# A change to a kernel

A Trainium2 kernel in raw Bass. Each change is traced through the code before it is run; then its result is given, and at the end why.

## The inputs

From the reference program:

~~~python
kernel_name = 'mk_macaron_d1_jaxref_r8_beb9ea'
_drawn_inputs = setup_inputs
def setup_inputs(seed: int=0):
    np.random.seed(seed)
    _w = jnp.asarray
    def _L0_attn_setup():
        import jax, jax.numpy as jnp
        import numpy as np
        D_MODEL = 128
        N_HEAD = 16
        HEAD_DIM = D_MODEL // N_HEAD
        EPS = 1e-06
        B, T = (4, 128)
        def _eml(x, agg, eps=EPS):
            return jnp.log(jnp.abs(x) + eps) - jnp.log(agg + eps)
        def _split_heads(t):
            b, s, _ = t.shape
            return t.reshape(b, s, N_HEAD, HEAD_DIM).transpose(0, 2, 1, 3)
        key = jax.random.key(seed)
        k0, k1, k2, k3 = jax.random.split(key, 4)
        x = jax.random.normal(k0, (B, T, D_MODEL), dtype=jnp.float32)
        bound = 0.1 / np.sqrt(D_MODEL)
        w_qkv = jax.random.uniform(k1, (3 * D_MODEL, D_MODEL), jnp.float32, -bound, bound)
        w_ky = jax.random.uniform(k2, (D_MODEL, D_MODEL), jnp.float32, -bound, bound)
        w_proj = jax.random.uniform(k3, (D_MODEL, D_MODEL), jnp.float32, -bound, bound)
        return {'x': x, 'w_qkv': w_qkv, 'w_ky': w_ky, 'w_proj': w_proj}
    _L0_attn_in = _L0_attn_setup()
    def _L0_ffn_setup():
        import jax, jax.numpy as jnp
        import numpy as np
        S, N, D, F, E = (256, 8, 128, 512, 8)
        STD = 0.02
        key = jax.random.key(seed)
        ks = jax.random.split(key, 5)
        x = jax.random.normal(ks[0], (S, N, D), dtype=jnp.float32)
        Wg = jax.random.normal(ks[1], (E, D), dtype=jnp.float32) * STD
        W1 = jax.random.normal(ks[2], (E, F, D), dtype=jnp.float32) * STD
        b1 = jnp.zeros((E, F), dtype=jnp.float32)
        W2 = jax.random.normal(ks[3], (E, D, F), dtype=jnp.float32) * STD
        b2 = jnp.zeros((E, D), dtype=jnp.float32)
        return {'x': x, 'Wg': Wg, 'W1': W1, 'b1': b1, 'W2': W2, 'b2': b2}
    _L0_ffn_in = _L0_ffn_setup()
    _d = {'L0_attn_x': _L0_attn_in['x'], 'L0_attn_w_qkv': _L0_attn_in['w_qkv'], 'L0_attn_w_ky': _L0_attn_in['w_ky'], 'L0_attn_w_proj': _L0_attn_in['w_proj'], 'L0_ffn_Wg': _L0_ffn_in['Wg'], 'L0_ffn_W1': _L0_ffn_in['W1'], 'L0_ffn_b1': _L0_ffn_in['b1'], 'L0_ffn_W2': _L0_ffn_in['W2'], 'L0_ffn_b2': _L0_ffn_in['b2']}
    _x0 = _d['L0_attn_x']
    _d['L0_attn_x'] = jax.random.normal(jax.random.fold_in(jax.random.key(seed), 1), (4, 512, 128), dtype=_x0.dtype)
    del _x0
    return _d
def setup_inputs(seed=0):
    import zlib
    import numpy as np
    out = dict(_drawn_inputs(seed))
    spreads = {'L0_ffn_b1': (0.0, 0.8), 'L0_ffn_b2': (0.0, 0.457)}
    factors = {'L0_attn_w_qkv': 8.0,
     'L0_attn_w_ky': 8.0,
     'L0_attn_w_proj': 8.0,
     'L0_ffn_Wg': 2.965,
     'L0_ffn_W1': 5.925,
     'L0_ffn_W2': 5.367}
    for name, (base, spread) in spreads.items():
        noise = np.random.default_rng([zlib.crc32(name.encode()), seed]).standard_normal(out[name].shape)
        drawn = base * np.exp(spread * noise) if base else spread * noise
        out[name] = jnp.asarray(drawn.astype(out[name].dtype))
    for name, factor in factors.items():
        out[name] = (out[name] * factor).astype(out[name].dtype)
    return out
~~~

## The kernel

This version passes the check below. Parts that the changes do not touch are left out, as marked.

~~~python
import numpy as np
import concourse.bass as bass
from concourse import mybir
from contextlib import ExitStack, contextmanager
P = 128
NT = 16
NB, TB = 4, 4
SEQ = TB * P
E, F = 8, 512
FC = F // P
W1_W = F + FC
RING = 4
NS = NT + E - 1
H, HD = 16, 8
HP = H // 2
TERMS = 3
Q_TERMS = (0, 0, 1, 1, 0, 2)
K_TERMS = (0, 1, 0, 1, 2, 0)
KROWS = HD * len(Q_TERMS)
EXP_AND_LN = 6
EPS = 1e-6
LN_EPS = 1e-5
SCALE = float(1.0 / np.sqrt(HD))
CLIP = 15.0 / SCALE
MASKED = -3.0e4
STEPS = NB * HP
LAG = HP + 4
SEG_J = ((0,), (3, 1), (2,))
SEG_N = (512, 512, 256)
SEG_MASK = (128, 0, 128)
QUAD = 32
WEIGH_TILES = ((0,), (1,), (2, 3))
AO_BANK, AO_K, AO_COL = 5, 5, 256
J_OFF = {0: 0, 3: 512, 1: 640, 2: 1024}
HEAD_W = 1280
STACK_DMAS = 16 * 2 * len(Q_TERMS)
GROUPS = -(-NS // 4)
A_AT = HP - 1
R_AT = A_AT + 1
Q_AT = R_AT + 1
C_AT = LAG + HP - 1
V_AT = C_AT + 1
N_AT = LAG + HP + 1
T_AT = N_AT + 1
P_AT = T_AT + 1
X_AT = P_AT + 1
LAST_STEP = STEPS + LAG + 2
END_STEP = (NB - 1) * HP + X_AT + 2
def stretches(stages):
    cuts = {0, 2, LAG, LAG + 2, LAG + 4, STEPS, STEPS + LAG, LAST_STEP, END_STEP}
    for at in stages:
        for b in range(NB):
            s = (b * HP + at) // 2 * 2
            cuts |= {s, s + 2}
    cuts = sorted(c for c in cuts if c <= END_STEP)
    return list(zip(cuts[:-1], cuts[1:]))
@contextmanager
def steps(engine, s0, s1):
    if s1 - s0 == 2 or s0 >= LAST_STEP:
        yield s0
    else:
        with engine.Fori(s0 // 2, s1 // 2) as m:
            yield m * 2
def build(nc, x_in, wattn_in, wg_in, w1_in, w2_in, b2_in, out):
    f32, bf16, u32, i32 = mybir.dt.float32, mybir.dt.bfloat16, mybir.dt.uint32, mybir.dt.int32
    ALU, ACT, AX = mybir.AluOpType, mybir.ActivationFunctionType, mybir.AxisListType.X
    ds = bass.ds
    ctx = ExitStack()
    with ctx:
        def sb(name, shape, dt=f32):
            return ctx.enter_context(nc.sbuf_tensor(name, shape, dt))
        def sem(name):
            return ctx.enter_context(nc.semaphore(name))
        X = sb("X", [P, NT, P])
# ... lines 75 to 77 left out
        XN2 = R1[:, 0:2048].rearrange("p (n d) -> p n d", n=NT)
        XNT2 = R1[:, 2048:4096]
        REM = R1[:, 4096:5120].rearrange("p (r n) -> p r n", r=2)
        WB = R1[:, 0:5120].rearrange("p (r n) -> p r n", r=2)
        QP3 = R1[:, 5120:5888].bitcast(bf16).rearrange("p (t n) -> p t n", t=TERMS)
        AOT = R1[:, 5888:6400]
        AO = R1[:, 6400:6976].rearrange("p (i h c) -> p i h c", i=TB, h=H)
        NUM = R1[:, 6976:7488].rearrange("p (i h c) -> p i h c", i=TB, h=H)
        OT = R1[:, 7488:8000]
        QREM = OT
        stats = R1[:, 8000:8096].rearrange("p (n s) -> p n s", n=NT)
        mv = R1[:, 8096:8128].rearrange("p (n s) -> p n s", n=NT)
        lnt = R1[:, 8128:8192].rearrange("p (k n) -> p k n", k=4)
        R2 = sb("R2", [P, 4608])
        XN1 = R2[:, 0:2048].rearrange("p (n d) -> p n d", n=NT)
        XNT1 = R2[:, 2048:4096]
        R2B = R2[:, :].bitcast(bf16).rearrange("p (r t n) -> p r t n", r=3, t=TERMS)
        R3 = sb("R3", [P, 24576])
        stacks = R3[:, :].bitcast(bf16).rearrange("p (s q n) -> p s q n", s=3, q=HP)
        QS, YS, KS = stacks[:, 0], stacks[:, 1], stacks[:, 2]
        XS = R3[:, 0:NS * P].rearrange("p (s d) -> p s d", s=NS)
        YO = R3[:, 2944:2944 + NS * P].rearrange("p (s d) -> p s d", s=NS)
        YG = R3[:, 5888:7936].rearrange("p (n d) -> p n d", n=NT)
        HT = R3[:, 8960:9984].rearrange("p (r n) -> p r n", r=2)
        BS = R3[0:TERMS, 9984:10496].bitcast(bf16)
        BL = R3[0:E, 12544:12672]
        BR = R3[0:E, 12672:12800]
        BT = R3[0:E, 13824:14016].bitcast(bf16).rearrange("p (t n) -> p t n", t=TERMS)
        XT = R3[:, 14784:15808].rearrange("p (r n) -> p r n", r=2)
# ... lines 107 to 119 left out
        QT = sb("QT", [P, NT, P])
        VF = sb("V", [P, NT * H * (HD + 1) + QUAD])
        V = VF[:, 0:NT * H * (HD + 1)].rearrange("p (n h c) -> p n h c", n=NT, h=H)
        QPS = sb("QPS", [P, 2, HP, SEQ], bf16)
        QB = QPS[:, :, :, :].rearrange("p r q n -> p (r q n)")[:, 0:2 * TERMS * 2 * SEQ]\
# ... lines 125 to 127 left out
        CL = [R2[:, 1536 + a:1536 + a + 2 * n].rearrange("p (r n) -> p r n", r=2)
              for a, n in ((0, P), (2 * P, 2 * P), (6 * P, 3 * P))] + [CL3]
        WA = sb("WA", [P, 5, P])
        WG = sb("WG", [P, E])
# ... lines 132 to 134 left out
        MA = sb("MA", [P, SEQ])
        MB = sb("MB", [P, 5 * P], i32)
# ... lines 137 to 145 left out
        coef = sb("coef", [P, NT])
        posi = sb("posi", [P, NT], u32)
        emap = sb("emap", [P, NS], u32)
        PS = ctx.enter_context(nc.psum_tensor("PS", [P, 8, 512], f32))
        xs_d = nc.dram_tensor("xs_d", (NS * P, P), f32, kind="Internal").ap()
        ys_d = nc.dram_tensor("ys_d", (NS * P, P), f32, kind="Internal").ap()
        bs_d = nc.dram_tensor("bias_terms_d", (TERMS, E * P), bf16, kind="Internal").ap()
        s_x = [sem(f"x_{b}_loaded") for b in range(NB)]
        s_wg = sem("gate_weights_loaded")
        s_wa = sem("attn_weights_loaded")
# ... lines 156 to 166 left out
        s_var = sem("variance_ready")
        s_std = sem("std_ready")
        s_xn = sem("xn_ready")
        s_tp = sem("xnt_transposed")
        s_xnt = sem("xnt_copied")
# ... lines 172 to 186 left out
        s_yg = [sem(f"y_{b}_gathered") for b in range(NB)]
        s_xr = sem("residual_ready")
        s_pj = sem("projection_done")
        s_hi = sem("first_term_ready")
        s_rem = sem("remainder_ready")
# ... lines 192 to 198 left out
        s_cl = sem("clipped")
# ... lines 200 to 228 left out
        UNITS = ((0, 0), (1, 0), (2, 0), (0, 1), (1, 1), (2, 1))
        WCOL = (0, 2, 3)
        def stack_rows(par, t):
            return slice(64 * par + HD * t, 64 * par + HD * t + HD)
        def half(w):
            return slice(w * 2 * SEQ, (w + 1) * 2 * SEQ)
        def spread(a, axis, n):
            shape = list(a.shape)
            shape[axis] = n
            return a.broadcast_to(shape)
        def ckf(b):
            return ck[:, b % 2, :, :].rearrange("p i h -> p (i h)")
        block = ctx.enter_context(nc.Block())
        def rows_of(terms, term):
            return [t for t in range(len(terms)) if terms[t] == term]
        @block.sync
        def _(sp):
# ... lines 246 to 253 left out
            sp.dma_start(W2, w2_in).then_inc(s_w2, 16)
            sp.dma_start(WA[:, :, :], wattn_in).then_inc(s_wa, 16)
            sp.wait_ge(s_bt, 1)
            sp.dma_start(bs_d.rearrange("t (e n) -> e t n", e=E), BT).then_inc(s_bd, 16)
            sp.wait_ge(s_bd, 16)
            sp.dma_start(BS, bs_d).then_inc(s_bs, 16)
            def load_w1(r, s, k, first):
                e = sp.value_load(emap[0:1, s:s + 1] if first else emap[0:1, ds(s, 1)],
                                  min_val=0, max_val=E - 1)
                if not first:
                    sp.wait_ge(s_h, s + (r * NS - RING + 1))
                sp.dma_start(W1[:, k, :], w1_in[ds(e, 1), :, :].rearrange("o p n -> p (o n)"))\
                    .then_inc(s_w1[k], 16)
            def store_y(r, s):
                sp.wait_ge(s_y, s + (r * NS + 1))
                sp.dma_start(ys_d[ds(s * P, P), :], YO[:, ds(s, 1), :]).then_inc(s_yd, 16)
            def slots(r):
                sp.wait_ge(s_pos, 2 * r + 2)
                for k in range(RING):
                    load_w1(r, k, k, True)
                sp.wait_ge(s_sct, 16 * NT * (r + 1))
                for g in range(0, NS, 4):
                    s1 = min(g + 4, NS)
                    sp.dma_start(XS[:, g:s1, :],
                                 xs_d[g * P:s1 * P, :].rearrange("(s p) d -> p s d", p=P))\
                        .then_inc(s_xs[r][g // 4], 16)
                with sp.Fori(0, NS // RING - 1) as g:
                    for k in range(RING):
                        load_w1(r, g * RING + (RING + k), k, False)
                        store_y(r, g * RING + k)
                done = (NS // RING - 1) * RING
                for k in range(NS % RING):
                    load_w1(r, done + RING + k, k, False)
                for s in range(done, NS):
                    store_y(r, s)
            slots(0)
            for u, (which, w) in enumerate(UNITS):
                dst = (QS, YS, KS)[which]
                for term, ready in enumerate((s_hi, s_mid, s_lo)):
                    sp.wait_ge(ready, 2 * (u + 1))
                    for t in rows_of(K_TERMS if which else Q_TERMS, term):
                        for par in range(2):
                            sp.dma_start(dst[stack_rows(par, t), :, half(w)],
                                         SP3[u][64 * par:64 * par + 64, term, :])\
# ... lines 298 to 300 left out
            for b in range(NB):
                if b >= 2:
                    sp.wait_ge(s_pb, 6 * HP * (b - 1))
                for term, ready in enumerate((s_qhi, s_qmid, s_qlo)):
                    sp.wait_ge(ready, b + 1)
                    for t in rows_of(Q_TERMS, term):
                        for par in range(2):
                            sp.dma_start(QPS[stack_rows(par, t), b % 2, :, :],
                                         QP3[64 * par:64 * par + 64, term, :]).then_inc(s_qps, 16)
            sp.wait_ge(s_pb, 6 * STEPS)
            sp.dma_start(BS, bs_d).then_inc(s_bs, 16)
            sp.wait_ge(s_pr, NB)
            sp.dma_start(W2, w2_in).then_inc(s_w2, 16)
            slots(1)
            for b in range(NB):
                sp.wait_ge(s_xr, NT + NB + TB * (b + 1))
                sp.dma_start(out[b * SEQ:(b + 1) * SEQ, :].rearrange("(n p) d -> p n d", p=P),
                             X[:, b * TB:(b + 1) * TB, :]).then_inc(s_out, 16)
            sp.wait_ge(s_out, 16 * NB)
        @block.gpsimd
        def _(pool):
# ... lines 322 to 352 left out
            def scatter(r):
                pool.wait_ge(s_pos, 2 * r + 1)
                if r == 0:
                    pool.wait_ge(s_zd, 16)
                for n in range(NT):
                    pool.indirect_dma_start(xs_d, bass.IndirectOffsetOnAxis(posi[:, n:n + 1], 0),
                                            XN1[:, n, :], None).then_inc(s_sct, 16)
            def gather(r):
                pool.wait_ge(s_yd, 16 * NS * (r + 1))
                for n in range(NT):
                    pool.indirect_dma_start(YG[:, n, :], None, ys_d,
                                            bass.IndirectOffsetOnAxis(posi[:, n:n + 1], 0))\
                        .then_inc(s_yg[n // TB], 16)
# ... lines 366 to 375 left out
            def link(ins):
                done[0] += 1
                ins.then_inc(s_pool, 1)
                pool.wait_ge(s_pool, done[0])
            def agg_sums(b):
                pool.wait_ge(s_e, 2 * TB * HP * (b + 1))
                a = agg[:, :, :, b * HP:(b + 1) * HP].rearrange("p i par s -> p (i par) s")
                by_pair = [rt[:, k, :].rearrange("p (i s) -> p i s", s=HP) for k in range(2)]
                link(pool.tensor_scalar(by_pair[0], a, 2.0, 5 * EPS, ALU.mult, ALU.add))
                pool.tensor_scalar(by_pair[1], a, 3 * EPS, None, ALU.add).then_inc(s_apre, 1)
            def scale_q(b):
                t4 = rt[:, 1, :]
                pool.wait_ge(s_arec, b + 1)
                link(pool.tensor_scalar(t4, t4, SCALE, None, ALU.mult))
                for i in range(TB):
                    q = QT[:, b * TB + i, :].rearrange("p (par d pair) -> p par d pair", par=2, d=HD)
                    r = spread(t4[:, i * H:(i + 1) * H].rearrange(
                        "p (par o pair) -> p par o pair", par=2, o=1), 2, HD)
                    pool.tensor_tensor(q, q, r, ALU.mult).then_inc(s_qsc, 1)
# ... lines 395 to 413 left out
            def scaled_q_terms(b):
                pool.wait_ge(s_qrem, b + 1)
                if b:
                    pool.wait_ge(s_qps, STACK_DMAS * b)
                pool.tensor_copy(QP3[:, 1, :], QREM).then_inc(s_qmid, 1)
                pool.wait_ge(s_qmid, b + 1)
                pool.tensor_tensor(QP3[:, 2, :], QREM, QP3[:, 1, :], ALU.subtract).then_inc(s_qlo, 1)
            def normalise(b):
# ... lines 422 to 427 left out
                pool.tensor_tensor(numf, numf, spread(rt[:, 5, :].rearrange("p (n o) -> p n o", o=1),
                                                      2, HD), ALU.mult).then_inc(s_num, 1)
            for s in range(END_STEP):
                for b in range(NB):
# ... lines 432 to 445 left out
        @block.scalar
        def _(act):
            def tables(number):
                act.add_instruction(mybir.InstLoadActFuncSet(
                    name=nc.get_next_instruction_name(), act_func_set_id=number,
                    engine=mybir.EngineType.Activation, ins=[], outs=[]))
            def layer_norm(k, xnt):
                act.wait_ge(s_var, k + 1)
                act.activation(lnt[:, 1, :], lnt[:, 0, :], ACT.Sqrt).then_inc(s_std, 1)
                for g in range(NB):
                    act.wait_ge(s_tp, NB * k + g + 1)
                    act.activation(xnt[:, g * SEQ:(g + 1) * SEQ], PS[:, g % 2, :], ACT.Copy)\
                        .then_inc(s_xnt, 1)
            def gelu(r, s, k):
                act.wait_ge(s_up, s + (r * NS + 1))
                for c in range(FC):
                    if c == 0 and (not isinstance(s, int) or s >= 2):
                        act.wait_ge(s_dn, s + (r * NS - 1))
                    last = act.activation(HT[:, k % 2, c * P:(c + 1) * P],
                                          PS[:, k % 2, c * P:(c + 1) * P], ACT.Gelu,
                                          bias=W1[:, k, F + c:F + c + 1])
                last.then_inc(s_h, 1)
            def ffn(r):
                layer_norm(2 * r, XNT1)
                act.wait_ge(s_sh, r + 1)
                act.activation(ex, sh, ACT.Exp).then_inc(s_ex, 1)
                for k in range(RING):
                    gelu(r, k, k)
                with act.Fori(1, NS // RING) as g:
                    for k in range(RING):
                        gelu(r, g * RING + k, k)
                for s in range(NS // RING * RING, NS):
                    gelu(r, s, s % RING)
            ffn(0)
            layer_norm(1, XNT2)
            def first_term(m):
                u, c = m // 2, m % 2
                act.wait_ge(s_pj, m + 1)
                if u == 5:
                    act.wait_ge(s_stk[0], STACK_DMAS)
                act.activation(SP3[u][:, 0, c * SEQ:(c + 1) * SEQ], PS[:, c, :], ACT.Copy)\
                    .then_inc(s_hi, 1)
            def second_term(m):
                u, c = m // 2, m % 2
                act.wait_ge(s_rem, m + 1)
                act.activation(SP3[u][:, 1, c * SEQ:(c + 1) * SEQ], REM[:, c, :], ACT.Copy)\
                    .then_inc(s_mid, 1)
            def terms(m0, m1):
                for m in range(m0, m1 + 1):
                    if m < m1:
                        first_term(m)
                    if m > m0:
                        second_term(m - 1)
            def q_rows(t):
                act.wait_ge(s_qv, t + 1)
                act.activation(QT[:, 2 * t:2 * t + 2, :],
                               PS[:, 2 + t % 2, :].rearrange("p (n c) -> p n c", n=2)[:, :, 0:P],
                               ACT.Copy).then_inc(s_qc, 1)
            terms(0, 6)
            for t in range(NT // 2):
                q_rows(t)
            terms(6, 12)
            def first_pass(s, tiles):
                for i in tiles:
                    n = (i + 1) * P
                    act.wait_ge(s_cl, 4 * s + (i + 1))
                    for par in range(2):
                        act.activation(CL[i][:, par, 0:n], CL[i][:, par, 0:n], ACT.Exp,
                                       scale=SCALE,
                                       accum_out=aggf[:, ds(s + (2 * i + par) * STEPS, 1)])\
                            .then_inc(s_e, 1)
            def second_pass(v):
                act.wait_ge(s_abs, 6 * v + 6)
                act.activation(WB[:, ds(v & 1, 1), :], WB[:, ds(v & 1, 1), :], ACT.Ln,
                               bias=1.0, scale=1.0).then_inc(s_ln, 1)
            def av_out(v):
                act.wait_ge(s_av, len(WEIGH_TILES) * v)
                act.activation(AOT, PS[:, 6, :], ACT.Copy).then_inc(s_aot, 1)
            tables(EXP_AND_LN)
            for s0, s1 in stretches((T_AT,)):
                with steps(act, s0, s1) as base:
                    for odd in range(2):
# ... lines 528 to 533 left out
                            second_pass(s - LAG)
                        for b in range(NB):
                            if s1 - s0 == 2 and s == b * HP + T_AT:
                                act.wait_ge(s_ot, b + 1)
                                act.wait_ge(s_qlo, min(b + 2, NB))
                                act.activation(OT, PS[:, 7, :], ACT.Copy).then_inc(s_otc, 1)
            ffn(1)
        @block.vector
        def _(dve):
            done = [0]
            def mark(ins, times=1):
                done[0] += times
                ins.then_inc(s_dve, 1)
            def settle():
                dve.wait_ge(s_dve, done[0])
            def link(ins):
                mark(ins)
                settle()
            def moments(b):
                for n in range(b * TB, (b + 1) * TB):
                    mark(dve.bn_stats(stats[:, n, :], X[:, n, :]))
                settle()
                for n in range(b * TB, (b + 1) * TB):
                    mark(dve.bn_aggr(mv[:, n, :], stats[:, n, :]))
            def layer_norm(k, xn):
                settle()
                dve.tensor_scalar(lnt[:, 0, :], mv[:, :, 1], LN_EPS, None, ALU.add).then_inc(s_var, 1)
                dve.wait_ge(s_std, k + 1)
                link(dve.reciprocal(lnt[:, 2, :], lnt[:, 1, :]))
                link(dve.tensor_tensor(lnt[:, 3, :], lnt[:, 2, :], lnt[:, 2, :], ALU.mult))
                link(dve.tensor_tensor(lnt[:, 3, :], lnt[:, 3, :], lnt[:, 0, :], ALU.mult))
                link(dve.tensor_scalar(lnt[:, 3, :], lnt[:, 3, :], -0.5, 1.5, ALU.mult, ALU.add))
                link(dve.tensor_tensor(lnt[:, 2, :], lnt[:, 2, :], lnt[:, 3, :], ALU.mult))
                for n in range(NT):
                    dve.tensor_scalar(xn[:, n, :], X[:, n, :], mv[:, n, 0:1], lnt[:, 2, n:n + 1],
                                      ALU.subtract, ALU.mult).then_inc(s_xn, 1)
            def over_n(a, k=NT):
                return spread(a.rearrange("p (o e) -> p o e", o=1), 1, k)
            def over_e(a, k=E):
                return spread(a.rearrange("p (n o) -> p n o", o=1), 2, k)
            def route(r):
                dve.wait_ge(s_sc, r + 1)
                sc = PS[:, 2, 0:NT * E].rearrange("p (n e) -> p n e", n=NT)
                link(dve.memset(oh[:, NT, :], 0.0))
                link(dve.reduce_max(mx, sc, axis=AX))
                dve.tensor_tensor(sh, sc, over_e(mx), ALU.subtract).then_inc(s_sh, 1)
                dve.wait_ge(s_sh, r + 1)
                dve.wait_ge(s_c, 7)
                link(dve.scalar_tensor_tensor(out=cand, in0=sh, scalar=0.0, in1=over_n(em8[:, :]),
                                              op0=ALU.is_ge, op1=ALU.mult))
                link(dve.tensor_reduce(cmin, cand, axis=AX, op=ALU.min))
                dve.tensor_tensor(oh[:, 0:NT, :], over_n(em8[:, :]), over_e(cmin), ALU.is_equal)\
                    .then_inc(s_oh, 1)
                dve.wait_ge(s_ex, r + 1)
                link(dve.reduce_sum(ssum, ex, axis=AX))
                link(dve.reciprocal(ssum, ssum))
                link(dve.tensor_scalar(coef[:, :], ssum, 0.5, None, ALU.mult))
                dve.wait_ge(s_rk, r + 1)
                link(dve.tensor_copy(cnt, PS[:, 3, NT * E:NT * E + E]))
                link(dve.tensor_tensor(ntc, over_e(cnt, NT), over_n(j128[:, :], E), ALU.is_gt))
                link(dve.reduce_sum(nt, ntc, axis=AX))
                link(dve.tensor_tensor(bsm, over_n(nt, E), lower8[:, :, :], ALU.mult))
                link(dve.reduce_sum(bst, bsm, axis=AX))
                link(dve.tensor_scalar(brow, bst, float(P), None, ALU.mult))
                link(dve.tensor_tensor(bend, bst, nt, ALU.add))
                link(dve.tensor_tensor(posm, PS[:, 3, 0:NT * E].rearrange("p (n e) -> p n e", n=NT),
                                       over_n(brow), ALU.add))
                link(dve.tensor_tensor(posm, posm, oh[:, 0:NT, :], ALU.mult))
                link(dve.reduce_sum(posf, posm, axis=AX))
                dve.tensor_copy(posi[:, :], posf).then_inc(s_pos, 1)
                link(dve.tensor_tensor(mapm, over_e(slot_no[:, :]), over_n(bend, NS), ALU.is_ge))
                link(dve.reduce_sum(mapf, mapm, axis=AX))
                link(dve.tensor_scalar(mapf, mapf, float(E - 1), None, ALU.min))
                dve.tensor_copy(emap[:, :], mapf).then_inc(s_pos, 1)
            def copy_xt(r, g, w):
                dve.wait_ge(s_px, g + (r * GROUPS + 1))
                dve.tensor_copy(XT[:, ds(g & 1, 1), 0:w], PS[:, ds((g & 1) + 4, 1), 0:w])\
                    .then_inc(s_vx, 1)
            def slot_out(r, s):
                dve.wait_ge(s_dn, s + (r * NS + 1))
                dve.tensor_copy(YO[:, ds(s, 1), :], PS[:, ds((s & 1) + 6, 1), 0:P]).then_inc(s_y, 1)
            def constants():
                dve.wait_ge(s_b, 16)
                link(dve.tensor_copy(BT[:, 0, :], BL))
                link(dve.tensor_tensor(BR, BL, BT[:, 0, :], ALU.subtract))
                link(dve.tensor_copy(BT[:, 1, :], BR))
                link(dve.tensor_tensor(BR, BR, BT[:, 1, :], ALU.subtract))
                dve.tensor_copy(BT[:, 2, :], BR).then_inc(s_bt, 1)
                dve.wait_ge(s_c, 7)
                link(dve.tensor_scalar(MB[:, :], MB[:, :], 1, None, ALU.logical_shift_right))
            def ffn(r):
                layer_norm(2 * r, XN1)
                if r == 0:
                    constants()
                route(r)
                copy_xt(r, 0, SEQ)
                with dve.Fori(0, GROUPS - 2) as g:
                    copy_xt(r, g + 1, SEQ)
                    for k in range(4):
                        slot_out(r, g * 4 + k)
                copy_xt(r, GROUPS - 1, (NS - 4 * (GROUPS - 1)) * P)
                for s in range(4 * (GROUPS - 2), NS):
                    slot_out(r, s)
                for b in range(NB):
                    dve.wait_ge(s_yg[b], 16 * TB * (r + 1))
                    for n in range(b * TB, (b + 1) * TB):
                        dve.scalar_tensor_tensor(out=X[:, n, :], in0=YG[:, n, :],
                                                 scalar=coef[:, n:n + 1], in1=X[:, n, :],
                                                 op0=ALU.mult, op1=ALU.add).then_inc(s_xr, 1)
                    if r == 0:
                        dve.wait_ge(s_xr, TB * (b + 1))
                        moments(b)
            for b in range(NB):
                dve.wait_ge(s_x[b], 16)
                moments(b)
            ffn(0)
            layer_norm(1, XN2)
            def remainder(m):
                u, c = m // 2, m % 2
                dve.wait_ge(s_hi, m + 1)
                if m >= 2:
                    dve.wait_ge(s_lo, m - 1)
                dve.tensor_tensor(REM[:, c, :], PS[:, c, :], SP3[u][:, 0, c * SEQ:(c + 1) * SEQ],
                                  ALU.subtract).then_inc(s_rem, 1)
            def v_rows(t):
                dve.wait_ge(s_qc, t + 1)
                for k in range(2):
                    dve.tensor_copy(V[:, 2 * t + k, :, 0:HD],
                                    PS[:, 2 + t % 2, k * 2 * P + P:(k + 1) * 2 * P].rearrange(
                                        "p (h c) -> p h c", h=H)).then_inc(s_vc, 1)
            for m in range(6):
                remainder(m)
            for t in range(NT // 2):
                v_rows(t)
            for m in range(6, 12):
                remainder(m)
            def clip_scores(s, i, first):
                n = (i + 1) * P
                dve.wait_ge(s_pa, 4 * s + (i + 1))
                if not first:
                    dve.wait_ge(s_e, 8 * s + (2 * i - 6))
                bank = 2 * (i % 2)
                dve.scalar_tensor_tensor(
                    out=CL[i][:, :, 0:n], in0=PS[:, bank:bank + 2, 0:n], scalar=-CLIP,
                    in1=spread(MA[:, SEQ - n:SEQ].rearrange("p (o n) -> p o n", o=1), 1, 2),
                    op0=ALU.max, op1=ALU.min).then_inc(s_cl, 1)
            def abs_scores(v, k, first):
                par, g = k // 3, k % 3
# ... lines 682 to 689 left out
            def heads_out(v):
                dve.wait_ge(s_aotp, (v >> 1) + 1)
                w = 2 * (HD + 1)
                for par in range(2):
                    at = ((v >> 1) & 3) * w + par * HP * (HD + 1)
                    dve.tensor_copy(
                        AO.rearrange("p i h c -> p i (h c)")[:, :, ds(at, w)],
                        PS[:, AO_BANK, AO_COL:AO_COL + TB * 2 * w].rearrange("p (i r) -> p i r", i=TB)
                        [:, :, par * w:(par + 1) * w]).then_inc(s_ao, 1)
            def v_prefix(b):
                dve.wait_ge(s_cv, b + 1)
                dve.wait_ge(s_ck, b + 1)
                if b:
                    dve.wait_ge(s_ot, b)
                dve.tensor_tensor(NUM.rearrange("p i h c -> p (i h) c"),
                                  PS[:, 7, :].rearrange("p (h c) -> p h c", c=HD),
                                  over_e(ckf(b), HD), ALU.mult).then_inc(s_vp, 1)
            def scaled_q_terms(b):
                dve.wait_ge(s_qt, b + 1)
                if b:
                    dve.wait_ge(s_qps, STACK_DMAS * b)
                dve.tensor_copy(QP3[:, 0, :], PS[:, 7, :]).then_inc(s_qhi, 1)
                dve.wait_ge(s_qhi, b + 1)
                dve.tensor_tensor(QREM, PS[:, 7, :], QP3[:, 0, :], ALU.subtract).then_inc(s_qrem, 1)
            def after(s):
                for b in range(NB):
                    at = s - b * HP
                    if at == R_AT:
                        dve.wait_ge(s_apre, b + 1)
                        dve.reciprocal(rt[:, 0:2, :], rt[:, 0:2, :]).then_inc(s_arec, 1)
                    if at == Q_AT:
                        scaled_q_terms(b)
                    if at == V_AT:
                        v_prefix(b)
                    if at == N_AT:
                        dve.wait_ge(s_dpre, b + 1)
                        dve.wait_ge(s_ao, HP * (b + 1))
                        den = rt[:, 5, :]
                        link(dve.tensor_tensor(den, den, AO.rearrange("p i h c -> p (i h) c")[:, :, HD],
                                               ALU.add))
                        dve.reciprocal(den, den).then_inc(s_drec, 1)
                    if at == X_AT:
                        dve.wait_ge(s_pr, b + 1)
                        xb = X[:, b * TB:(b + 1) * TB, :]
                        dve.tensor_tensor(xb, PS[:, 7, :].rearrange("p (n d) -> p n d", n=TB), xb,
                                          ALU.add).then_inc(s_xr, 1)
                        dve.wait_ge(s_xr, NT + b + 1)
                        moments(b)
            dve.wait_ge(s_lo, 12)
# ... lines 739 to 746 left out
                            if LAG <= s0 < STEPS + LAG:
                                abs_scores(v, k, s0 == LAG)
                            if k == AO_K and odd and LAG + 2 <= s0 < LAST_STEP:
                                heads_out(v - 3)
                        if s1 - s0 == 2:
                            after(s)
            ffn(1)
        @block.tensor
        def _(pe):
            def layer_norm(k, xn):
                for g in range(NB):
                    pe.wait_ge(s_xn, NT * k + TB * (g + 1))
                    if g >= 2:
                        pe.wait_ge(s_xnt, NB * k + g - 1)
                    for j in range(TB):
                        last = pe.transpose(PS[:, g % 2, j * P:(j + 1) * P], xn[:, g * TB + j, :],
                                            ident[:, :])
                    last.then_inc(s_tp, 1)
                    if k != 1 and g:
                        gate(k // 2, g - 1)
                if k != 1:
                    gate(k // 2, NB - 1)
            def gate(r, g):
                pe.wait_ge(s_xnt, 2 * NB * r + g + 1)
                for n in range(g * TB, (g + 1) * TB):
                    last = pe.matmul(PS[:, 2, n * E:(n + 1) * E], XNT1[:, n * P:(n + 1) * P], WG[:, :],
                                     start=True, stop=True)
                if g == NB - 1:
                    last.then_inc(s_sc, 1)
            def route(r):
                pe.wait_ge(s_oh, r + 1)
                pe.matmul(PS[:, 3, 0:(NT + 1) * E], utri[:, :], oh, start=True, stop=False)
                for n in range(NT):
                    last = pe.matmul(PS[:, 3, (n + 1) * E:(NT + 1) * E], onesb[:, :],
                                     spread(oh[:, n:n + 1, :], 1, NT - n), start=False, stop=n == NT - 1)
                last.then_inc(s_rk, 1)
            def slot_transposes(r, g):
                pe.wait_ge(s_xs[r][g], 16)
                if g >= 2:
                    pe.wait_ge(s_vx, r * GROUPS + g - 1)
                for s in range(4 * g, min(4 * g + 4, NS)):
                    last = pe.transpose(PS[:, 4 + g % 2, (s % 4) * P:(s % 4 + 1) * P], XS[:, s, :],
                                        ident[:, :])
                last.then_inc(s_px, 1)
# ... lines 791 to 802 left out
            def down(r, s):
                e = pe.value_load(emap[0:1, s:s + 1], min_val=0, max_val=E - 1)
                pe.wait_ge(s_h, r * NS + s + 1)
                if s >= 2:
                    pe.wait_ge(s_y, r * NS + s - 1)
                pe.matmul(PS[:, 6 + s % 2, 0:P], onesb[0:TERMS, :], BS[:, ds(e * P, P)],
                          start=True, stop=False)
                for c in range(FC):
                    last = pe.matmul(PS[:, 6 + s % 2, 0:P], HT[:, s % 2, c * P:(c + 1) * P],
                                     W2[:, ds(e * F + c * P, P)], start=False, stop=c == FC - 1)
                last.then_inc(s_dn, 1)
            def ring_uses(k):
                return len(range(k, NS, RING))
            def ffn(r):
                layer_norm(2 * r, XN1)
                route(r)
                pe.wait_ge(s_pos, 2 * r + 2)
                pe.wait_ge(s_bs, 16 * (r + 1))
                slot_transposes(r, 0)
                for s in range(NS + 1):
                    if s < NS:
                        up(r, s)
                        if s % 4 == 1 and s // 4 + 1 < GROUPS:
                            slot_transposes(r, s // 4 + 1)
                    if s == 1:
                        pe.wait_ge(s_w2, 16 * (r + 1))
                    if s >= 1:
                        down(r, s - 1)
            pe.wait_ge(s_c, 7)
            pe.wait_ge(s_wg, 16)
            ffn(0)
            layer_norm(1, XN2)
            pe.wait_ge(s_wa, 16)
            pe.wait_ge(s_xnt, 2 * NB)
            def project(m):
                which, w = UNITS[m // 2]
                if m >= 2:
                    pe.wait_ge(s_hi, m - 1)
                    pe.wait_ge(s_rem, m - 1)
                at = w * 2 * SEQ + (m % 2) * SEQ
                pe.matmul(PS[:, m % 2, :], WA[:, WCOL[which], :], XNT2[:, at:at + SEQ],
                          start=True, stop=True).then_inc(s_pj, 1)
            def q_v_rows(t):
                if t >= 2:
                    pe.wait_ge(s_qc, t - 1)
                    pe.wait_ge(s_vc, 2 * (t - 1))
                for k in range(2):
                    n = 2 * t + k
                    last = pe.matmul(PS[:, 2 + t % 2, k * 2 * P:(k + 1) * 2 * P],
                                     XNT2[:, n * P:(n + 1) * P], WA[:, 0:2, :], start=True, stop=True)
                last.then_inc(s_qv, 1)
            for m in range(6):
                project(m)
            for t in range(NT // 2):
                q_v_rows(t)
            for m in range(6, 12):
                project(m)
            def scores_a(s, i):
                b, hp, n = s // HP, s % HP, (i + 1) * P
                a = 4 * s + i
                if a >= 2:
                    pe.wait_ge(s_cl, a - 1)
                for par in range(2):
                    rows = slice(64 * par, 64 * par + KROWS)
                    last = pe.matmul(PS[:, 2 * (i % 2) + par, 0:n],
                                     QS[rows, hp, (b * TB + i) * P:(b * TB + i + 1) * P],
                                     YS[rows, hp, b * SEQ:b * SEQ + n], start=True, stop=True)
                last.then_inc(s_pa, 1)
# ... lines 871 to 886 left out
            def weigh(v, tiles):
                b, hp = v // HP, v % HP
                if tiles[0] == 0:
                    pe.wait_ge(s_ln, v + 1)
                    if v >= 2:
                        pe.wait_ge(s_aot, v // 2)
                for j in tiles:
                    for par in range(2):
                        quad = QUAD * (2 * par + v % 2)
                        at = par * HEAD_W + J_OFF[j]
                        head = ((b * TB + j) * H + par * HP + hp) * (HD + 1)
                        last = pe.matmul(PS[quad:quad + QUAD, 6, j * P:SEQ], VF[:, head:head + QUAD],
                                         WB[:, v % 2, at:at + SEQ - j * P],
                                         start=j == 0, stop=j == TB - 1)
                last.then_inc(s_av, 1)
# ... lines 902 to 923 left out
            def after(s):
                for b in range(NB):
                    at = s - b * HP
                    if at == Q_AT:
                        pe.wait_ge(s_qsc, TB * (b + 1))
                        if b >= 2:
                            pe.wait_ge(s_xr, NT + b - 1)
                        for i in range(TB):
                            last = pe.transpose(PS[:, 7, i * P:(i + 1) * P], QT[:, b * TB + i, :],
                                                ident[:, :])
                        last.then_inc(s_qt, 1)
                    if at == T_AT:
                        pe.wait_ge(s_num, b + 1)
                        for i in range(TB):
                            last = pe.transpose(PS[:, 7, i * P:(i + 1) * P],
                                                NUM[:, i, :, :].rearrange("p h c -> p (h c)"), ident[:, :])
                        last.then_inc(s_ot, 1)
                    if at == P_AT:
                        pe.wait_ge(s_otc, b + 1)
                        for i in range(TB):
                            last = pe.matmul(PS[:, 7, i * P:(i + 1) * P], OT[:, i * P:(i + 1) * P],
                                             WA[:, 4, :], start=True, stop=True)
                        last.then_inc(s_pr, 1)
            pe.wait_ge(s_hi, 12)
            pe.wait_ge(s_rem, 12)
            pe.wait_ge(s_qc, NT // 2)
            pe.wait_ge(s_vc, NT)
# ... lines 951 to 963 left out
                        scores_b(v, k)
                    if k < TB and s % HP == C_AT % HP and 0 <= s - C_AT < STEPS:
                        v_prefix((s - C_AT) // HP, k)
                    if 1 <= v <= STEPS and k >= 3:
                        weigh(v - 1, WEIGH_TILES[k - 3])
                after(s)
            ffn(1)
def kernel(L0_attn_x, L0_attn_w_qkv, L0_attn_w_ky, L0_attn_w_proj, L0_ffn_Wg, L0_ffn_W1, L0_ffn_b1,
           L0_ffn_W2, L0_ffn_b2):
    import concourse.bacc as bacc
    from concourse.bass_utils import run_bass_kernel_spmd
    def c(a):
        return np.ascontiguousarray(a)
    wq, wk, wv = np.split(np.asarray(L0_attn_w_qkv), 3, axis=0)
    def by_channel(w):
        return np.transpose(np.asarray(w).reshape(HP, 2, HD, P), (1, 2, 0, 3)).reshape(P, P).T
    def by_head(w):
        return np.transpose(np.asarray(w).reshape(HP, 2, HD, P), (1, 0, 2, 3)).reshape(P, P).T
    proj = np.transpose(np.asarray(L0_attn_w_proj).reshape(P, HP, 2, HD), (2, 1, 3, 0)).reshape(P, P)
    wattn = np.stack([by_channel(wq), by_head(wv), by_channel(L0_attn_w_ky), by_channel(wk), proj], 1)
    arrays = {
        "x": c(np.asarray(L0_attn_x).reshape(NT * P, P)),
        "wattn": c(wattn),
        "wg": c(np.asarray(L0_ffn_Wg).T),
        "w1": c(np.concatenate([np.transpose(np.asarray(L0_ffn_W1), (0, 2, 1)),
                                np.transpose(np.asarray(L0_ffn_b1).reshape(E, FC, P), (0, 2, 1))], 2)),
        "w2": c(np.transpose(np.asarray(L0_ffn_W2).reshape(E, P, FC, P), (3, 0, 2, 1)).reshape(P, E * F)),
        "b2": c(L0_ffn_b2),
    }
    nc = bacc.Bacc("TRN2", target_bir_lowering=False, num_devices=1)
    args = [nc.dram_tensor(n, a.shape, mybir.dt.from_np(a.dtype), kind="ExternalInput").ap()
            for n, a in arrays.items()]
    out = nc.dram_tensor("out", (NT * P, P), mybir.dt.float32, kind="ExternalOutput").ap()
    build(nc, *args, out)
    r = run_bass_kernel_spmd(nc, [arrays], core_ids=[0])
    return r.results[0]["out"].reshape(NB, SEQ, P)
~~~

## The check

Each version is built for the chip and then run in the instruction-level simulator with its race detector on. The run must end, and the outputs must be finite and agree with the reference within bounds. A version can fail by a data race, a semaphore race, a deadlock, NaN or inf, wrong values, a read of memory that it has not written, or a refusal by the build. The simulator fills memory that was never written with NaN and refuses most reads of bytes that still belong to an earlier tile.

## Change 1, to the kernel above

~~~diff
--- before.py
+++ after.py
@@ -46,6 +46,8 @@
 X_AT = P_AT + 1
 LAST_STEP = STEPS + LAG + 2
 END_STEP = (NB - 1) * HP + X_AT + 2
+LN_PARTS = ((0, 0, 4), (1, 0, 2), (1, 2, 4), (2, 0, 3), (2, 3, 4))
+LN_EARLY = (NB - 1) * HP + X_AT - 1
 def stretches(stages):
     cuts = {0, 2, LAG, LAG + 2, LAG + 4, STEPS, STEPS + LAG, LAST_STEP, END_STEP}
     for at in stages:
@@ -97,7 +99,7 @@
         QS, YS, KS = stacks[:, 0], stacks[:, 1], stacks[:, 2]
         XS = R3[:, 0:NS * P].rearrange("p (s d) -> p s d", s=NS)
         YO = R3[:, 2944:2944 + NS * P].rearrange("p (s d) -> p s d", s=NS)
-        YG = R3[:, 5888:7936].rearrange("p (n d) -> p n d", n=NT)
+        YG = R3[:, 20480:22528].rearrange("p (n d) -> p n d", n=NT)
         HT = R3[:, 8960:9984].rearrange("p (r n) -> p r n", r=2)
         BS = R3[0:TERMS, 9984:10496].bitcast(bf16)
         BL = R3[0:E, 12544:12672]
@@ -288,6 +290,8 @@
                     store_y(r, s)
             slots(0)
             for u, (which, w) in enumerate(UNITS):
+                if u == 2:
+                    sp.wait_ge(s_xr, NT)
                 dst = (QS, YS, KS)[which]
                 for term, ready in enumerate((s_hi, s_mid, s_lo)):
                     sp.wait_ge(ready, 2 * (u + 1))
@@ -449,10 +453,12 @@
                 act.add_instruction(mybir.InstLoadActFuncSet(
                     name=nc.get_next_instruction_name(), act_func_set_id=number,
                     engine=mybir.EngineType.Activation, ins=[], outs=[]))
-            def layer_norm(k, xnt):
-                act.wait_ge(s_var, k + 1)
-                act.activation(lnt[:, 1, :], lnt[:, 0, :], ACT.Sqrt).then_inc(s_std, 1)
-                for g in range(NB):
+            def layer_norm(part, xnt):
+                k, b0, b1 = LN_PARTS[part]
+                act.wait_ge(s_var, part + 1)
+                act.activation(lnt[:, 1, b0 * TB:b1 * TB], lnt[:, 0, b0 * TB:b1 * TB], ACT.Sqrt)\
+                    .then_inc(s_std, 1)
+                for g in range(b0, b1):
                     act.wait_ge(s_tp, NB * k + g + 1)
                     act.activation(xnt[:, g * SEQ:(g + 1) * SEQ], PS[:, g % 2, :], ACT.Copy)\
                         .then_inc(s_xnt, 1)
@@ -466,7 +472,6 @@
                                           bias=W1[:, k, F + c:F + c + 1])
                 last.then_inc(s_h, 1)
             def ffn(r):
-                layer_norm(2 * r, XNT1)
                 act.wait_ge(s_sh, r + 1)
                 act.activation(ex, sh, ACT.Exp).then_inc(s_ex, 1)
                 for k in range(RING):
@@ -476,8 +481,8 @@
                         gelu(r, g * RING + k, k)
                 for s in range(NS // RING * RING, NS):
                     gelu(r, s, s % RING)
+            layer_norm(0, XNT1)
             ffn(0)
-            layer_norm(1, XNT2)
             def first_term(m):
                 u, c = m // 2, m % 2
                 act.wait_ge(s_pj, m + 1)
@@ -501,10 +506,11 @@
                 act.activation(QT[:, 2 * t:2 * t + 2, :],
                                PS[:, 2 + t % 2, :].rearrange("p (n c) -> p n c", n=2)[:, :, 0:P],
                                ACT.Copy).then_inc(s_qc, 1)
-            terms(0, 6)
-            for t in range(NT // 2):
-                q_rows(t)
-            terms(6, 12)
+            for w in range(2):
+                layer_norm(1 + w, XNT2)
+                terms(6 * w, 6 * w + 6)
+                for t in range(4 * w, 4 * w + 4):
+                    q_rows(t)
             def first_pass(s, tiles):
                 for i in tiles:
                     n = (i + 1) * P
@@ -537,6 +543,8 @@
                                 act.wait_ge(s_ot, b + 1)
                                 act.wait_ge(s_qlo, min(b + 2, NB))
                                 act.activation(OT, PS[:, 7, :], ACT.Copy).then_inc(s_otc, 1)
+            layer_norm(3, XNT1)
+            layer_norm(4, XNT1)
             ffn(1)
         @block.vector
         def _(dve):
@@ -555,16 +563,19 @@
                 settle()
                 for n in range(b * TB, (b + 1) * TB):
                     mark(dve.bn_aggr(mv[:, n, :], stats[:, n, :]))
-            def layer_norm(k, xn):
+            def layer_norm(part, xn):
+                _, b0, b1 = LN_PARTS[part]
+                var, std, inv, tmp = (lnt[:, j, b0 * TB:b1 * TB] for j in range(4))
                 settle()
-                dve.tensor_scalar(lnt[:, 0, :], mv[:, :, 1], LN_EPS, None, ALU.add).then_inc(s_var, 1)
-                dve.wait_ge(s_std, k + 1)
-                link(dve.reciprocal(lnt[:, 2, :], lnt[:, 1, :]))
-                link(dve.tensor_tensor(lnt[:, 3, :], lnt[:, 2, :], lnt[:, 2, :], ALU.mult))
-                link(dve.tensor_tensor(lnt[:, 3, :], lnt[:, 3, :], lnt[:, 0, :], ALU.mult))
-                link(dve.tensor_scalar(lnt[:, 3, :], lnt[:, 3, :], -0.5, 1.5, ALU.mult, ALU.add))
-                link(dve.tensor_tensor(lnt[:, 2, :], lnt[:, 2, :], lnt[:, 3, :], ALU.mult))
-                for n in range(NT):
+                dve.tensor_scalar(var, mv[:, b0 * TB:b1 * TB, 1], LN_EPS, None, ALU.add)\
+                    .then_inc(s_var, 1)
+                dve.wait_ge(s_std, part + 1)
+                link(dve.reciprocal(inv, std))
+                link(dve.tensor_tensor(tmp, inv, inv, ALU.mult))
+                link(dve.tensor_tensor(tmp, tmp, var, ALU.mult))
+                link(dve.tensor_scalar(tmp, tmp, -0.5, 1.5, ALU.mult, ALU.add))
+                link(dve.tensor_tensor(inv, inv, tmp, ALU.mult))
+                for n in range(b0 * TB, b1 * TB):
                     dve.tensor_scalar(xn[:, n, :], X[:, n, :], mv[:, n, 0:1], lnt[:, 2, n:n + 1],
                                       ALU.subtract, ALU.mult).then_inc(s_xn, 1)
             def over_n(a, k=NT):
@@ -622,7 +633,6 @@
                 dve.wait_ge(s_c, 7)
                 link(dve.tensor_scalar(MB[:, :], MB[:, :], 1, None, ALU.logical_shift_right))
             def ffn(r):
-                layer_norm(2 * r, XN1)
                 if r == 0:
                     constants()
                 route(r)
@@ -634,20 +644,20 @@
                 copy_xt(r, GROUPS - 1, (NS - 4 * (GROUPS - 1)) * P)
                 for s in range(4 * (GROUPS - 2), NS):
                     slot_out(r, s)
-                for b in range(NB):
-                    dve.wait_ge(s_yg[b], 16 * TB * (r + 1))
-                    for n in range(b * TB, (b + 1) * TB):
-                        dve.scalar_tensor_tensor(out=X[:, n, :], in0=YG[:, n, :],
-                                                 scalar=coef[:, n:n + 1], in1=X[:, n, :],
-                                                 op0=ALU.mult, op1=ALU.add).then_inc(s_xr, 1)
-                    if r == 0:
-                        dve.wait_ge(s_xr, TB * (b + 1))
-                        moments(b)
+            def residual(r, b):
+                dve.wait_ge(s_yg[b], 16 * TB * (r + 1))
+                for n in range(b * TB, (b + 1) * TB):
+                    dve.scalar_tensor_tensor(out=X[:, n, :], in0=YG[:, n, :],
+                                             scalar=coef[:, n:n + 1], in1=X[:, n, :],
+                                             op0=ALU.mult, op1=ALU.add).then_inc(s_xr, 1)
+                if r == 0:
+                    dve.wait_ge(s_xr, TB * (b + 1))
+                    moments(b)
             for b in range(NB):
                 dve.wait_ge(s_x[b], 16)
                 moments(b)
+            layer_norm(0, XN1)
             ffn(0)
-            layer_norm(1, XN2)
             def remainder(m):
                 u, c = m // 2, m % 2
                 dve.wait_ge(s_hi, m + 1)
@@ -661,12 +671,22 @@
                     dve.tensor_copy(V[:, 2 * t + k, :, 0:HD],
                                     PS[:, 2 + t % 2, k * 2 * P + P:(k + 1) * 2 * P].rearrange(
                                         "p (h c) -> p h c", h=H)).then_inc(s_vc, 1)
-            for m in range(6):
+            residual(0, 0)
+            residual(0, 1)
+            layer_norm(1, XN2)
+            residual(0, 2)
+            remainder(0)
+            remainder(1)
+            residual(0, 3)
+            for m in range(2, 6):
                 remainder(m)
-            for t in range(NT // 2):
+            for t in range(4):
                 v_rows(t)
+            layer_norm(2, XN2)
             for m in range(6, 12):
                 remainder(m)
+            for t in range(4, NT // 2):
+                v_rows(t)
             def clip_scores(s, i, first):
                 n = (i + 1) * P
                 dve.wait_ge(s_pa, 4 * s + (i + 1))
@@ -750,11 +770,17 @@
                                 heads_out(v - 3)
                         if s1 - s0 == 2:
                             after(s)
+                            if s == LN_EARLY:
+                                layer_norm(3, XN1)
+            layer_norm(4, XN1)
             ffn(1)
+            for b in range(NB):
+                residual(1, b)
         @block.tensor
         def _(pe):
-            def layer_norm(k, xn):
-                for g in range(NB):
+            def layer_norm(part, xn):
+                k, b0, b1 = LN_PARTS[part]
+                for g in range(b0, b1):
                     pe.wait_ge(s_xn, NT * k + TB * (g + 1))
                     if g >= 2:
                         pe.wait_ge(s_xnt, NB * k + g - 1)
@@ -764,7 +790,7 @@
                     last.then_inc(s_tp, 1)
                     if k != 1 and g:
                         gate(k // 2, g - 1)
-                if k != 1:
+                if k != 1 and b1 == NB:
                     gate(k // 2, NB - 1)
             def gate(r, g):
                 pe.wait_ge(s_xnt, 2 * NB * r + g + 1)
@@ -814,7 +840,6 @@
             def ring_uses(k):
                 return len(range(k, NS, RING))
             def ffn(r):
-                layer_norm(2 * r, XN1)
                 route(r)
                 pe.wait_ge(s_pos, 2 * r + 2)
                 pe.wait_ge(s_bs, 16 * (r + 1))
@@ -830,10 +855,8 @@
                         down(r, s - 1)
             pe.wait_ge(s_c, 7)
             pe.wait_ge(s_wg, 16)
+            layer_norm(0, XN1)
             ffn(0)
-            layer_norm(1, XN2)
-            pe.wait_ge(s_wa, 16)
-            pe.wait_ge(s_xnt, 2 * NB)
             def project(m):
                 which, w = UNITS[m // 2]
                 if m >= 2:
@@ -851,12 +874,17 @@
                     last = pe.matmul(PS[:, 2 + t % 2, k * 2 * P:(k + 1) * 2 * P],
                                      XNT2[:, n * P:(n + 1) * P], WA[:, 0:2, :], start=True, stop=True)
                 last.then_inc(s_qv, 1)
-            for m in range(6):
-                project(m)
-            for t in range(NT // 2):
-                q_v_rows(t)
-            for m in range(6, 12):
-                project(m)
+            pe.wait_ge(s_wa, 16)
+            for w in range(2):
+                if w:
+                    pe.wait_ge(s_hi, 6)
+                    pe.wait_ge(s_rem, 6)
+                layer_norm(1 + w, XN2)
+                pe.wait_ge(s_xnt, NB + 2 * w + 2)
+                for m in range(6 * w, 6 * w + 6):
+                    project(m)
+                for t in range(4 * w, 4 * w + 4):
+                    q_v_rows(t)
             def scores_a(s, i):
                 b, hp, n = s // HP, s % HP, (i + 1) * P
                 a = 4 * s + i
@@ -967,6 +995,10 @@
                     if 1 <= v <= STEPS and k >= 3:
                         weigh(v - 1, WEIGH_TILES[k - 3])
                 after(s)
+                if s == LN_EARLY:
+                    pe.wait_ge(s_cl, TB * STEPS)
+                    layer_norm(3, XN1)
+            layer_norm(4, XN1)
             ffn(1)
 def kernel(L0_attn_x, L0_attn_w_qkv, L0_attn_w_ky, L0_attn_w_proj, L0_ffn_Wg, L0_ffn_W1, L0_ffn_b1,
            L0_ffn_W2, L0_ffn_b2):
~~~

### Trace

1. Hunks in order.
 - Constants: `LN_PARTS` and `LN_EARLY`.
 - `YG`: moves from R3 5888:7936 to 20480:22528.
 - SP: new wait `s_xr >= NT` before unit 2's stack DMAs.
 - ACT: `layer_norm` goes by part (`lnt`, `s_var`, `s_std`, banks 0/1, `s_xnt`); it leaves `ffn`; terms and `q_rows` are split per half; parts 3 and 4 follow the attention loop.
 - DVE: `layer_norm` by part; `residual` leaves `ffn`; new order of residual, remainder and `v_rows`; part 3 at step 47, part 4 after the loop.
 - PE: `layer_norm` by part with gates; projection by halves; waits on `s_hi`, `s_rem`, `s_wa`, `s_xnt`; part 3 behind `s_cl`.

2. Constants. HP=8 and LAG=12 give N_AT=21, T_AT=22, P_AT=23, X_AT=24, LAST_STEP=46, END_STEP=50, LN_EARLY=24+23=47. Batch 2's X_AT is step 40 and batch 3's is 48, so part 3 (tiles 0..11) runs after the first three batches are updated. On DVE it sits under `if s1 - s0 == 2`. The cuts hold 46 (LAST_STEP) and 50; 48 enters through batch 3's X_AT, provided DVE's left-out `stretches` call lists X_AT. The X_AT branch itself needs that already. The stretch 46..48 then has length 2 and s is the integer 47.

3. YG. KS begins at 16384 f32 in R3 and each pair takes 1024 f32, so 20480:22528 is KS pairs 4 and 5. Does a stack DMA overwrite YG before the residuals read it? Units 0 and 1 write QS (0:8192) and YS (8192:16384). Units 2 and 5 write KS. Unit 2 is behind `sp.wait_ge(s_xr, NT)`, and 16 increments are exactly the four `residual(0, b)` calls. The old YG place lay in QS, so the move is what lets unit 0 start early. Lines 107 to 119 are left out, so whether another R3 view lies there is not visible.

4. What else in R3 do units 0 and 1 overwrite? XS, YO, HT, XT, BS, BL and BR. Unit 0's first DMA waits `s_hi >= 2`, which needs project(1), which needs `s_xnt >= 6`, which needs part 1's `s_xn`, after `residual(0, 0)` and its wait `s_yg[0]`. Pool gathers only after `pool.wait_ge(s_yd, 16 * NS * (r + 1))`, all 23 stores of YO landed, and those follow every `down`. The full count means landed, as the Trainium skill's DMA page says. Those buffers are finished.

5. Part counts. `s_var` and `s_std` rise once per part; both sides wait part+1, and all three engines take parts 0, 1, 2, 3, 4 in order. `s_xn` totals 16, 24, 32, 44, 48. PE asks 16k+4(g+1): 20 and 24 for part 1, 28 and 32 for part 2, 36, 40 and 44 for part 3, 48 for part 4. `s_tp` and `s_xnt` run 4k+g+1 unchanged. The gates of k=2: part 3 does gate(1,0) and gate(1,1); part 4 does gate(1,2) at g=3, then gate(1,3) under `b1 == NB`. None is lost, and `s_sc` still rises once.

6. Arithmetic inside DVE `layer_norm`. `var` is read only after the `s_std` wait, which follows its own `s_var` increment. `inv` and `tmp` steps are linked. Before part 1, `residual(0,1)` waits `s_xr >= 8` and its moments are settled at the top. `residual(0,2)` then writes X, stats and mv columns disjoint from part 1's. The generator unpacks into four slices, legal fp32 SBUF operands for DVE and ACT. This holds.

7. Banks 0/1 in the projection. Part 1's g=0,1 transposes go to banks 0 and 1; `pe.wait_ge(s_xnt, NB + 2 * w + 2)` gives 6, so both are copied before project(0). Before part 2, are projections 4 and 5 still being read? PE waits `s_hi` 6 and `s_rem` 6, covering ACT's and DVE's reads of m=0..5. After part 2 it waits 8. `q_v_rows` 0..3 reads tiles 0..7 only, and project 0..5 reads columns 0..1023: the half already transposed.

8. Is there a cycle? DVE: residual 0, 1, part 1, residual 2, remainder 0, 1, residual 3, remainder 2..5, v_rows 0..3, part 2, remainder 6..11, v_rows 4..7. ACT: part 1, terms 0..5, q_rows 0..3, part 2, terms 6..11, q_rows 4..7. PE: part 1, project 0..5, q_v 0..3, part 2, and the same again.
 - Residual 3 waits only the gather, already issued.
 - project(2) needs `s_rem` 1, from remainder(0).
 - ACT's q_rows(0) needs terms through second_term(5), so `s_rem` 6; remainder(5) needs `s_lo` 4, which comes from left-out Pool lines.
 - PE's q_v(2) waits `s_qc` 1 and `s_vc` 2, both reachable then.
 - SP's wait on `s_xr` 16 comes after unit 1; residual 3 needs nothing from SP by then.
 - first_term(10) needs `s_stk[0]`, unit 0's DMAs, issued earlier.
 No cycle appears.

9. Part 3's PSUM. Banks 0..3 hold scores_a outputs read by `clip_scores`. `pe.wait_ge(s_cl, TB * STEPS)` is 128 = 4*32, every clip. Gate's bank 2 is inside that too. scores_b's banks are left out, but weigh(31) at step 44 waits `s_ln` 32, and `second_pass(31)` waits `s_abs` 192, all its readers. P_AT writes bank 7 earlier on PE, and DVE's X_AT reads bank 7, while LN uses 0, 1 and 2; no bank is shared. Part 3's g=2 reuses bank 0 behind `s_xnt >= 9`.

10. Part 3's SBUF. XN1 tiles 0..11 are R2 0:1536; the printed CL slices start at 1536 and XNT1 at 2048 overlaps CL. Could ACT's last exps still use CL? Pool's `agg_sums(3)` waits `s_e` 256, then raises `s_apre`; DVE waits 4 at R_AT (step 32), before part 3. XNT1 is written by ACT itself, after `s_tp`, after that. CL3 and SP3's places are left out; lnt at R1 8128:8192 lies outside OT, NUM and WB. If SP3[5] reuses R2's first third, as the wait on `s_stk[0]` suggests, its stack DMAs feed the scores long before step 47.

11. Deadlock at step 47? DVE blocks on `s_std` 4, given by ACT after its loop. ACT's last printed need there is `s_ot` 4 at step 46, from PE step 46, fed by Pool's normalise and DVE's N_AT at step 45. PE passes P_AT (needs `s_otc` 4) before its part 3 waits, so DVE's X_AT at 48 finds `s_pr` 4. ACT then copies three groups while DVE goes on to part 4. It closes.

12. End. `residual(1, b)` after `ffn(1)` keeps its `s_yg` waits at 128, and the total of `s_xr` is still 16+4+16, as the output DMAs want. YG's second use falls after all scores, since `slots(1)` follows `s_pb` and `s_pr`.

13. Weighing: no fault in the printed lines. The riskiest new access is YG in KS while unit stacks are being written; `sp.wait_ge(s_xr, NT)` closes it. What remains is hidden aliasing in R3 near 20480 and the Pool's left-out order. The forecast is a pass.

Verdict before the run: it passes the check (chance of passing: 84 in 100).

### Result

The version passed the check.

## Why change 1 passed

A near version failed with a data race:

~~~text
RaceCondition: Single-core race (core 0)
WRITE(R3) without proper synchronization with prior op READ(R3) which is DVE instruction #154, but this WRITE is only synchronized with DVE instructions through #151. The current op is SDMA packets on HWDGE queue of SP (qSPDynamicHW) engines 0,1,2,3,4,5,6,7 (#63 on engine 0).
[cut]
~~~

From that version to this one:

~~~diff
--- before.py
+++ after.py
@@ -100,5 +100,5 @@
         XS = R3[:, 0:NS * P].rearrange("p (s d) -> p s d", s=NS)
         YO = R3[:, 2944:2944 + NS * P].rearrange("p (s d) -> p s d", s=NS)
-        YG = R3[:, 5888:7936].rearrange("p (n d) -> p n d", n=NT)
+        YG = R3[:, 20480:22528].rearrange("p (n d) -> p n d", n=NT)
         HT = R3[:, 8960:9984].rearrange("p (r n) -> p r n", r=2)
         BS = R3[0:TERMS, 9984:10496].bitcast(bf16)
@@ -291,4 +291,6 @@
             slots(0)
             for u, (which, w) in enumerate(UNITS):
+                if u == 2:
+                    sp.wait_ge(s_xr, NT)
                 dst = (QS, YS, KS)[which]
                 for term, ready in enumerate((s_hi, s_mid, s_lo)):
~~~

The place most easily broken is `YG`, now read while the projection runs: `residual(0, 2)` and `residual(0, 3)` come after part 1 of the norm, which already lets `project(0)`, `project(1)` and unit 0's first-term stack DMAs proceed. `YG` at 20480:22528 lies in `KS` pairs 4 and 5, first written by unit 2, and `sp.wait_ge(s_xr, NT)` holds that until all 16 residual operations are done.

The near version kept `YG` at 5888:7936 without the wait. That is inside `QS`, unit 0's target. Unit 0's first-term DMAs wait only for `s_hi`, whose chain reaches DVE through part 1's 8 `s_xn` increments, which bring the count to 24. Its first half of pair 7 is 7168:7680, which holds `YG` tiles 10 to 13.

The message reports an SP-queue write to R3 against DVE read #154, ordered only through #151. Likely #151 is part 1's last normalise and #154 tile 10's residual, the first in that range; the message does not name the pair.

In the kernel before the change the old place was safe: all residuals preceded `layer_norm(1, XN2)`, and PE waited `s_xnt` at `2 * NB` before projecting.

The rule comes from the message: a DMA's write needs synchronization with an earlier compute read of the same bytes. The new address and the wait supply it.

The trace in hindsight. The forecast was right. Step 3 decided it: it placed the new `YG` in `KS` pairs 4 and 5 and closed the overwrite with `sp.wait_ge(s_xr, NT)`; it also saw that the old range lay in `QS`, unit 0's target. Steps 3 and 10 left hidden views of R3, CL3 and SP3 open, step 8 rested on Pool lines for `s_lo`, and step 11 on `normalise`; the pass reports no fault there in the simulator. What a chip does was not run.

To carry over. When a split stage lets a consumer's DMAs start before all reads of an aliased buffer, compute which DMA first overwrites each range and check that its semaphore chain covers the last read, not only the reads before the split.
